# A change to a kernel

A Trainium2 kernel in raw Bass. Each change is traced through the code before it is run; then its result is given, and at the end why.

## The kernel

This version passes the check below.

~~~python
from contextlib import ExitStack
from math import prod
import concourse.bass as bass
from concourse import mybir
F32 = mybir.dt.float32
F32R = mybir.dt.float32r
I32 = mybir.dt.int32
ALU = mybir.AluOpType
ACT = mybir.ActivationFunctionType
AX_X = mybir.AxisListType.X
P = 128
BANK = 512
NEG_INF = -1e30
XQ = {1: 0, 2: 1, 7: 2, 6: 3, 4: 4, 5: 5, 3: 6}
WQ = {1: 0, 2: 1, 3: 2, 5: 3, 7: 4, 6: 5, 4: 6}
NP = 7
def cond_resid_kernel(nc, x, fside, shared_gate, prompt_type, Wg, Wu, Wd, Sg, Su, Sd, W1, b1, v, out):
    B, S, D = x.shape
    E, _, F = Wg.shape
    A = W1.shape[1]
    KD = D // P
    NT = S // BANK
    NJ = S // P
    NEXP = E + 1
    FT = F // P
    CHUNK = 4
    PAIR = 2
    LAG = 2
    HB = LAG + 1
    RING = 6
    RAWS = 2
    JB = BANK // D
    NB = NJ // JB
    PIECE = 2
    XA = D + 1
    uses, groups = [], []
    for e in range(E):
        for c in range(FT // CHUNK):
            n0 = len(uses)
            for f in range(CHUNK):
                uses.append((e, c * CHUNK + f))
            for b in range(B):
                for f in range(CHUNK):
                    groups.append((b, n0 + f, f == 0, f == CHUNK - 1))
    n0 = len(uses)
    for f in (*range(FT), *range(FT - RING)):
        uses.append((E, f))
    for b in range(B):
        for f in range(FT):
            groups.append((b, n0 + f + b * (FT - RING), f == 0, f == FT - 1))
    NU, NG = len(uses), len(groups)
    final_group = [max(i for i, g in enumerate(groups) if g[1] == n) for n in range(NU)]
    first_group = [min(i for i, g in enumerate(groups) if g[1] == n) for n in range(NU)]
    first_of_b = [min(i for i, g in enumerate(groups) if g[0] == b) for b in range(B)]
    round_at = {}
    for n in range(2, NU):
        at = n - 2
        if n >= CHUNK:
            at = max(first_group[n] - 7 + n % CHUNK, max(round_at) + 1)
        if n >= RING:
            at = max(at, final_group[n - RING])
        assert at <= first_group[n] - 2 and at not in round_at
        round_at[at] = n
    end_of_b = [max(i for i, g in enumerate(groups) if g[0] == b) for b in range(B)]
    acc_before = [sum(g[3] for g in groups[:i]) for i in range(NG)]
    acc_of_b = [acc_before[end_of_b[b]] + 1 for b in range(B)]
    x_dram = x.rearrange("b (h j p) d -> b h p j d", p=P, j=PIECE)
    out_dram = out.rearrange("b (h j p) d -> b h p j d", p=P, j=PIECE)
    with ExitStack() as ctx:
        base = (nc.sbuf_base + 511) // 512 * 512
        cursor = [base]
        def place(name, shape, dt, offset):
            return nc.alloc_sbuf_tensor_at(name, shape, dt, offset=offset)
        def sb(name, shape, dt=F32):
            offset = cursor[0]
            cursor[0] += (prod(shape[1:]) * 4 + 31) // 32 * 32
            return place(name, shape, dt, offset)
        def bank(name):
            return ctx.enter_context(nc.psum_tensor(name, [P, BANK], F32))
        def sem(name):
            return ctx.enter_context(nc.semaphore(name))
        xT = sb("xT", [P, B, KD, S])
        l1_at = []
        xs_hi, xs_lo = [], []
        for b in range(B):
            l1_at.append(cursor[0])
            xs_hi.append(sb(f"xs_hi{b}", [P, NP, BANK], F32R))
            xs_lo.append(sb(f"xs_lo{b}", [P, NP, BANK], F32R))
            cursor[0] = l1_at[b] + 5 * S * 4 + (NJ * XA * 4 + 511) // 512 * 512 + S * 4
        s_tmp = [place(f"s_tmp{n}", [P, BANK], F32, l1_at[n // 2] + (2 * NP + n % 2) * BANK * 4) for n in range(4)]
        raw = sb("raw", [P, RAWS, 8, PAIR * P])
        raw_d = sb("raw_d", [P, RAWS, PAIR, D])
        wd_hi = sb("wd_hi", [P, RING, D], F32R)
        wd_lo = sb("wd_lo", [P, RING, D], F32R)
        wq_hi = sb("wq_hi", [P, RING // 2, NP, P], F32R)
        wq_lo = sb("wq_lo", [P, RING // 2, NP, P], F32R)
        x_at = cursor[0]
        wq_hi2 = sb("wq_hi2", [P, RING // 2, NP, P], F32R)
        wq_lo2 = sb("wq_lo2", [P, RING // 2, NP, P], F32R)
        x_nat = place("x_nat", [P, B, NJ, D], F32, x_at)
        silu0 = sb("silu0", [P, 2, BANK])
        silu1 = sb("silu1", [P, BANK])
        p7_sb = sb("p7_sb", [P, BANK])
        v_part = sb("v_part", [P, BANK])
        gate1 = sb("gate1", [P, BANK])
        up1 = sb("up1", [P, BANK])
        blank = place("blank", [P, BANK], F32R, cursor[0])
        h1 = sb("h1", [P, BANK])
        h_hi = [sb(f"h_hi{t}", [P, HB, BANK], F32R) for t in range(NT)]
        h_lo = [sb(f"h_lo{t}", [P, HB, BANK], F32R) for t in range(NT)]
        probs = sb("probs", [P, B, E])
        sg = sb("sg", [P, B])
        sg_rest = sb("sg_rest", [P, B])
        gates = sb("gates", [P, B, NEXP])
        ptype_i = sb("ptype_i", [P, B], I32)
        ptype = sb("ptype", [P, B])
        is_pre = sb("is_pre", [P, B])
        is_post = sb("is_post", [P, B])
        w_before = sb("w_before", [P, B])
        w_after = sb("w_after", [P, B])
        w_self = sb("w_self", [P, B])
        f_before = sb("f_before", [P, B])
        f_after = sb("f_after", [P, B])
        f_self = sb("f_self", [P, B])
        W1_sb = sb("W1_sb", [P, KD, A])
        b1_sb = sb("b1_sb", [A, 1])
        v_sb = sb("v_sb", [A, 1])
        v_rep = sb("v_rep", [A, P])
        ones = sb("ones", [P, P])
        zero = sb("zero", [P, 1])
        warm = sb("warm", [P, 1])
        ident = sb("ident", [P, P])
        before = sb("before", [P, P])
        after = sb("after", [P, P])
        eye = sb("eye", [P, NJ, NJ])
        pos_i = sb("pos_i", [P, NJ], I32)
        pos = sb("pos", [P, NJ])
        blk_before = sb("blk_before", [NJ, NJ])
        blk_after = sb("blk_after", [NJ, NJ])
        mask = sb("mask", [P, B, P])
        mask_part = sb("mask_part", [P, P])
        blk_mask = sb("blk_mask", [NJ, B, NJ])
        blk_part = sb("blk_part", [NJ, NJ])
        cnt_rest = sb("cnt_rest", [P, B])
        cnt_slope = sb("cnt_slope", [P, B])
        cnt = sb("cnt", [P, B, NJ])
        score_col = sb("score_col", [P, B, NJ])
        blk_max = sb("blk_max", [P, B, NJ])
        blk_max_diag = sb("blk_max_diag", [NJ, B, NJ])
        blk_max_col = sb("blk_max_col", [NJ, B])
        e_blk = sb("e_blk", [P, B, NJ])
        e_diag = sb("e_diag", [P, B, NJ, NJ])
        blk_sum = sb("blk_sum", [NJ, B, D + 1])
        den = sb("den", [P, B, NJ])
        rden = sb("rden", [P, B, NJ])
        assert cursor[0] <= nc.sbuf_usable_end
        score, score_self, max_before, qmax, attnT, carry, x1, probT = [], [], [], [], [], [], [], []
        for b in range(B):
            at = l1_at[b]
            for name, where in (("score", score), ("score_self", score_self), ("max_before", max_before),
                                ("qmax", qmax)):
                where.append(place(f"{name}{b}", [P, S], F32, at))
                at += S * 4
            attnT.append(place(f"attnT{b}", [A, S], F32, at))
            at += S * 4
            carry.append(place(f"carry{b}", [NJ, S], F32, at))
            at += S * 4
            x1.append(place(f"x1_{b}", [P, NJ, XA], F32, at))
            probT.append(score_self[b][:].rearrange("p (j q) -> p j q", q=P))
        acc = [[bank(f"acc{d}{t}") for t in range(NT)] for d in range(KD)]
        g_ps = bank("g_ps")
        e_ps = bank("e_ps")
        v_ps = [bank(f"v_ps{i}") for i in range(2)]
        x_loaded = [[sem(f"x_loaded{b}{i}") for i in range(NJ // PIECE)] for b in range(B)]
        gates_loaded = sem("gates_loaded")
        l1_loaded = sem("l1_loaded")
        ones_ready = sem("ones_ready")
        blank_ready = sem("blank_ready")
        warm_done = sem("warm_done")
        ident_ready = sem("ident_ready")
        const_step = sem("const_step")
        gate_step = sem("gate_step")
        xT_done = sem("xT_done")
        xT_copied = sem("xT_copied")
        xT_own = sem("xT_own")
        s_done = [sem(f"s_done{b}") for b in range(B)]
        xs_own = sem("xs_own")
        xs_hi_done = [sem(f"xs_hi_done{b}") for b in range(B)]
        xs_split = [sem(f"xs_split{b}") for b in range(B)]
        staged = [sem(f"staged{s}") for s in range(RAWS)]
        t_step = sem("t_step")
        gu0_hi_done = sem("gu0_hi_done")
        gu0_split = sem("gu0_split")
        gu_hi_done = sem("gu_hi_done")
        gu_split = sem("gu_split")
        d_hi_done = sem("d_hi_done")
        d_split = sem("d_split")
        p_done = {q: sem(f"p{q}_done") for q in range(1, NP + 1)}
        seeded = sem("seeded")
        silu0_done = sem("silu0_done")
        p7_copied = sem("p7_copied")
        v_copied = sem("v_copied")
        gate1_done = sem("gate1_done")
        up1_done = sem("up1_done")
        silu1_done = sem("silu1_done")
        h_done = [sem(f"h_done{t}") for t in range(NT)]
        h_hi_done = [sem(f"h_hi_done{t}") for t in range(NT)]
        h_split = [sem(f"h_split{t}") for t in range(NT)]
        down_done = [sem(f"down_done{t}") for t in range(NT)]
        acc_read = [sem(f"acc_read{t}") for t in range(NT)]
        attn_done = sem("attn_done")
        tanh_done = sem("tanh_done")
        x1_done = sem("x1_done")
        x1_copied = sem("x1_copied")
        x1_ones = sem("x1_ones")
        score_done = sem("score_done")
        score_copied = sem("score_copied")
        self_copied = sem("self_copied")
        col_done = sem("col_done")
        col_ready = sem("col_ready")
        dve_l1 = sem("dve_l1")
        e_done = sem("e_done")
        carry_arg = sem("carry_arg")
        carry_done = sem("carry_done")
        prob_done = sem("prob_done")
        sum_done = sem("sum_done")
        sum_copied = sem("sum_copied")
        pool_done = sem("pool_done")
        out_done = sem("out_done")
        stored = sem("stored")
        DVE_L1 = {}
        def dve_steps(b, *names):
            for name in names:
                DVE_L1[name, b] = len(DVE_L1) + 1
        HEAD = 2
        dve_steps(0, "colprod", "before0", "after0", "before", "after", "max1", "qmax", "parg",
                  "blkmax", "diag", "blkcol", "earg", "ediag")
        dve_steps(0, *(f"{n}{j}" for j in range(HEAD) for n in ("den", "rden")))
        dve_steps(1, "blkmax", "diag", "blkcol", "earg", "before0", "after0", "before", "after", "ediag",
                  "max1", "qmax", "parg")
        dve_steps(0, *(f"{n}{j}" for j in range(HEAD, NJ) for n in ("den", "rden")))
        dve_steps(1, *(f"{n}{j}" for j in range(NJ) for n in ("den", "rden")))
        L1_AT = end_of_b[0] + LAG + 1
        ATTN = [e_ps, g_ps]
        X1 = [[e_ps, g_ps], [g_ps, e_ps]]
        SCORE = [[e_ps, g_ps], [acc[d][NT - 1] for d in range(KD)]]
        COL = e_ps[:, 0:NJ]
        SUM = [ps[0:NJ, 0:D + 1] for ps in (v_ps[0], acc[0][NT - 1])]
        POOLED = [v_ps[1], v_ps[0], *(acc[d][0] for d in range(KD))]
        def weights(n):
            hi, lo = (wq_hi, wq_lo) if n % RING < RING // 2 else (wq_hi2, wq_lo2)
            return hi[:, n % RING % (RING // 2)], lo[:, n % RING % (RING // 2)]
        CONST_STEPS = 2 + 2 + 1 + 1 + 1 + 7 + 3 + 3 + B * (2 + 4 + 3 + 2)
        SQ = {7: 0, 5: 1, 6: 2, 3: 3}
        BLOCK = {1: (0, 0), 2: (0, 1), 4: (1, 1)}
        ROUNDED = ((1, 2, 4, 7, 6, 5, 3), tuple(XQ))
        def x_source(b, q):
            if q in SQ:
                return s_tmp[SQ[q]][:]
            t, k = BLOCK[q]
            return xT[:, b, k, t * BANK:(t + 1) * BANK] if b else acc[k][t][:]
        def h_of(t, i):
            return h1[:] if t else v_ps[i % 2][:]
        block = ctx.enter_context(nc.Block())
        def load_pair(queue, m):
            e, f = uses[m * PAIR]
            g, u, d = (Wg[e], Wu[e], Wd[e]) if e < E else (Sg, Su, Sd)
            s, cols = m % RAWS, slice(f * P, (f + PAIR) * P)
            queue.dma_start(raw[:, s, 1:3, :],
                            g[:, cols].rearrange("(k p) f -> p k f", p=P)).then_inc(staged[s], 16)
            queue.dma_start(raw[:, s, 0:4:3, :],
                            u[:, cols].rearrange("(k p) f -> p k f", p=P)).then_inc(staged[s], 16)
            queue.dma_start(raw_d[:, s, :, :],
                            d[cols, :].rearrange("(j p) d -> p j d", p=P)).then_inc(staged[s], 16)
        @block.sync
        def _(sp):
            def load_x(b, t):
                n = NJ // PIECE // NT
                for i in range(t * n, (t + 1) * n):
                    sp.dma_start(x_nat[:, b, i * PIECE:(i + 1) * PIECE, :], x_dram[b, i]).then_inc(x_loaded[b][i], 16)
            for t in range(NT):
                load_x(0, t)
            load_pair(sp, 1)
            for t in range(NT):
                load_x(1, t)
            sp.dma_start(ptype_i[:], prompt_type.unsqueeze(0).broadcast_to([P, B])).then_inc(l1_loaded, 16)
            sp.dma_start(W1_sb[:], W1.rearrange("(k p) a -> p k a", p=P)).then_inc(l1_loaded, 16)
            sp.dma_start(b1_sb[:], b1.unsqueeze(1)).then_inc(l1_loaded, 16)
            sp.dma_start(v_sb[:], v.unsqueeze(1)).then_inc(l1_loaded, 16)
            for m in range(RAWS, NU // PAIR):
                sp.wait_ge(d_split, (m - RAWS + 1) * PAIR)
                load_pair(sp, m)
            for b in range(B):
                for i in range(NJ // PIECE):
                    sp.wait_ge(out_done, b * NJ + (i + 1) * PIECE)
                    sp.dma_start(out_dram[b, i], x_nat[:, b, i * PIECE:(i + 1) * PIECE, :]).then_inc(stored, 16)
            sp.wait_ge(stored, 16 * B * NJ // PIECE)
        @block.gpsimd
        def _(pool):
            steps = [0]
            t_steps = [0]
            def const(ins):
                steps[0] += 1
                ins.then_inc(const_step, 1)
                pool.wait_ge(const_step, steps[0])
            def t_made(ins):
                t_steps[0] += 1
                ins.then_inc(t_step, 1)
                pool.wait_ge(t_step, t_steps[0])
            nc.gpsimd.memset(zero[:], 0.0).then_inc(ones_ready, 1)
            nc.gpsimd.memset(ones[:], 1.0).then_inc(ones_ready, 1)
            pool.wait_ge(ones_ready, 2)
            nc.gpsimd.affine_select(out=ident[:], in_=ones[:], compare_op=ALU.is_equal, fill=0.0, base=0,
                                    pattern=[[1, P]], channel_multiplier=-1).then_inc(ident_ready, 1)
            def split(src, hi, lo, n, hi_done, hi_count, lo_done):
                nc.gpsimd.tensor_tensor(hi, src, zero[:, 0:1].unsqueeze(2).broadcast_to([P, n, P]),
                                        ALU.add).then_inc(hi_done, 1)
                pool.wait_ge(hi_done, hi_count)
                nc.gpsimd.tensor_tensor(lo, src, hi.bitcast(F32), ALU.subtract).then_inc(lo_done, 1)
            def combine(s, cols):
                w = raw[:, s, :, cols]
                n = cols.stop - cols.start
                t_made(nc.gpsimd.tensor_tensor(w[:, 4:6, :], w[:, 1:4:2, :],
                                               w[:, 0:1, :].broadcast_to([P, 2, n]), ALU.subtract))
                t_made(nc.gpsimd.tensor_tensor(w[:, 6, :], w[:, 3, :], w[:, 4, :], ALU.add))
                t_made(nc.gpsimd.tensor_tensor(w[:, 7, :], w[:, 2, :], w[:, 6, :], ALU.subtract))
            def split_d(n):
                s, j = n // PAIR % RAWS, n % PAIR
                if n >= RING:
                    pool.wait_ge(down_done[1], final_group[n - RING] + 1)
                nc.gpsimd.tensor_tensor(wd_hi[:, n % RING, :], raw_d[:, s, j, :], zero[:, 0:1].broadcast_to([P, D]),
                                        ALU.add).then_inc(d_hi_done, 1)
                pool.wait_ge(d_hi_done, n + 1)
                nc.gpsimd.tensor_tensor(wd_lo[:, n % RING, :], raw_d[:, s, j, :], wd_hi[:, n % RING, :].bitcast(F32),
                                        ALU.subtract).then_inc(d_split, 1)
            def split_tile(n):
                s, j = n // PAIR % RAWS, n % PAIR
                cols = slice(j * P, (j + 1) * P)
                hi, lo = weights(n)
                w = raw[:, s, :, cols]
                if j == 0:
                    pool.wait_ge(staged[s], (n // PAIR // RAWS + 1) * 3 * 16)
                if n == 0:
                    split(w[:, 1:3, :], hi[:, 0:2, :], lo[:, 0:2, :], 2, gu0_hi_done, 1, gu0_split)
                    combine(s, cols)
                    split(w[:, 3:8, :], hi[:, 2:NP, :], lo[:, 2:NP, :], NP - 2, gu_hi_done, 1, gu_split)
                else:
                    if n == 1:
                        combine(s, cols)
                    elif j == 0:
                        combine(s, slice(0, PAIR * P))
                    pool.wait_ge(gu_hi_done, n + 1)
                    nc.gpsimd.tensor_tensor(lo, w[:, 1:8, :], hi.bitcast(F32), ALU.subtract).then_inc(gu_split, 1)
                split_d(n)
            def constants():
                for m, sign in ((before, 1), (after, -1)):
                    const(nc.gpsimd.affine_select(out=m[:], in_=ones[:], compare_op=ALU.is_gt, fill=0.0, base=0,
                                                  pattern=[[sign, P]], channel_multiplier=-sign))
                for m, sign in ((blk_before, 1), (blk_after, -1)):
                    const(nc.gpsimd.affine_select(out=m[:], in_=ones[0:NJ, 0:NJ], compare_op=ALU.is_gt, fill=0.0,
                                                  base=0, pattern=[[sign, NJ]], channel_multiplier=-sign))
                const(nc.gpsimd.affine_select(out=eye[:], in_=ones[:, 0:NJ * NJ].rearrange("p (i j) -> p i j", j=NJ),
                                              compare_op=ALU.is_equal, fill=0.0, base=0,
                                              pattern=[[1, NJ], [-1, NJ]], channel_multiplier=0))
                const(nc.gpsimd.iota(pos_i[:], pattern=[[P, NJ]], base=0, channel_multiplier=1))
                const(nc.gpsimd.tensor_copy(pos[:], pos_i[:]))
            def flags():
                pool.wait_ge(l1_loaded, 4 * 16)
                const(nc.gpsimd.tensor_scalar(v_rep[:], ones[0:A, :], v_sb[:, 0:1], None, ALU.mult))
                const(nc.gpsimd.tensor_copy(ptype[:], ptype_i[:]))
                const(nc.gpsimd.tensor_scalar(is_pre[:], ptype[:], 0.0, None, ALU.is_equal))
                const(nc.gpsimd.tensor_scalar(is_post[:], ptype[:], 1.0, None, ALU.is_equal))
                const(nc.gpsimd.tensor_scalar(w_before[:], is_post[:], -1.0, 1.0, ALU.mult, ALU.add))
                const(nc.gpsimd.tensor_scalar(w_after[:], is_pre[:], -1.0, 1.0, ALU.mult, ALU.add))
                const(nc.gpsimd.tensor_tensor(w_self[:], is_pre[:], is_post[:], ALU.add))
                for flag, w in ((f_before, w_before), (f_after, w_after), (f_self, w_self)):
                    const(nc.gpsimd.tensor_scalar(flag[:], w[:], 1.0, -NEG_INF, ALU.subtract, ALU.mult))
                const(nc.gpsimd.tensor_tensor(cnt_slope[:], w_before[:], w_after[:], ALU.subtract))
                const(nc.gpsimd.tensor_scalar(cnt_rest[:], w_after[:], float(S - 1), None, ALU.mult))
                const(nc.gpsimd.tensor_tensor(cnt_rest[:], cnt_rest[:], w_self[:], ALU.add))
            def masks(b):
                one = slice(b, b + 1)
                const(nc.gpsimd.tensor_scalar(cnt[:, b, :], pos[:], cnt_slope[:, one], cnt_rest[:, one],
                                              ALU.mult, ALU.add))
                const(nc.gpsimd.tensor_scalar(mask[:, b, :], ident[:], w_self[:, one], None, ALU.mult))
                for m, w in ((before, w_before), (after, w_after)):
                    const(nc.gpsimd.tensor_scalar(mask_part[:], m[:], w[:, one], None, ALU.mult))
                    const(nc.gpsimd.tensor_tensor(mask[:, b, :], mask[:, b, :], mask_part[:], ALU.add))
                const(nc.gpsimd.tensor_scalar(blk_mask[:, b, :], blk_before[:], w_before[0:NJ, one], None, ALU.mult))
                const(nc.gpsimd.tensor_scalar(blk_part[:], blk_after[:], w_after[0:NJ, one], None, ALU.mult))
                const(nc.gpsimd.tensor_tensor(blk_mask[:, b, :], blk_mask[:, b, :], blk_part[:], ALU.add))
                for m in (mask[:, b, :], blk_mask[:, b, :]):
                    const(nc.gpsimd.tensor_scalar(m, m, 1.0, -NEG_INF, ALU.subtract, ALU.mult))
            EXTRA = {12: constants, 16: flags, 20: lambda: masks(0), 24: lambda: masks(1)}
            for n in range(NU):
                if n in EXTRA:
                    EXTRA[n]()
                split_tile(n)
            assert steps[0] == CONST_STEPS
            for b in range(B):
                pool.wait_ge(p_done[3], end_of_b[b] + 1)
                nc.gpsimd.memset(x1[b][:, :, D:XA], 1.0).then_inc(x1_ones, 1)
                pool.wait_ge(dve_l1, DVE_L1["qmax", b])
                nc.gpsimd.tensor_tensor(carry[b][:].rearrange("i (j p) -> i j p", p=P),
                                        blk_mask[:, b, :].unsqueeze(2).broadcast_to([NJ, NJ, P]),
                                        qmax[b][0:NJ, :].rearrange("i (j p) -> i j p", p=P),
                                        ALU.subtract).then_inc(carry_arg, 1)
        @block.scalar
        def _(act):
            load_pair(act, 0)
            act.dma_start(probs[:], fside.unsqueeze(0).broadcast_to([P, B, E])).then_inc(gates_loaded, 16)
            act.dma_start(sg[:], shared_gate.unsqueeze(0).broadcast_to([P, B])).then_inc(gates_loaded, 16)
            act.wait_ge(ones_ready, 2)
            nc.scalar.activation(warm[:], zero[:], ACT.Silu).then_inc(warm_done, 1)
            def copy_xT(b, *blocks):
                for t, k in blocks:
                    act.wait_ge(xT_done, (b * NT + t) * KD + k + 1)
                    nc.scalar.activation(xT[:, b, k, t * BANK:(t + 1) * BANK], acc[k][t][:],
                                         ACT.Copy).then_inc(xT_copied, 1)
            def round_x(b, q):
                if q in SQ:
                    act.wait_ge(s_done[b], SQ[q] + 1)
                elif b == 0:
                    act.wait_ge(xT_done, BLOCK[q][0] * KD + BLOCK[q][1] + 1)
                nc.scalar.activation(xs_hi[b][:, XQ[q], :], x_source(b, q), ACT.Copy).then_inc(xs_hi_done[b], 1)
            def round_w(n):
                act.wait_ge(t_step, 3 * (n // PAIR + 2 if n >= PAIR else n + 1))
                if n >= RING:
                    act.wait_ge(p_done[3], final_group[n - RING] + 1)
                elif n >= RING // 2:
                    act.wait_ge(xT_done, B * KD * NT)
                s, j = n // PAIR % RAWS, n % PAIR
                nc.scalar.activation(weights(n)[0], raw[:, s, 1:8, j * P:(j + 1) * P], ACT.Copy).then_inc(gu_hi_done, 1)
            def seed(i):
                act.wait_ge(p_done[1], i + 1)
                if i >= 2:
                    act.wait_ge(h_split[0], i - 1)
                nc.scalar.activation(v_ps[i % 2][:], g_ps[:], ACT.Copy).then_inc(seeded, 1)
            def gate_first(i):
                act.wait_ge(p_done[2], i + 1)
                if i >= 2:
                    act.wait_ge(h_done[0], i - 1)
                nc.scalar.activation(silu0[:, i % 2, :], g_ps[:], ACT.Silu).then_inc(silu0_done, 1)
            def keep_p7(i):
                act.wait_ge(p_done[7], i + 1)
                if i:
                    act.wait_ge(up1_done, i)
                nc.scalar.activation(p7_sb[:], e_ps[:], ACT.Copy).then_inc(p7_copied, 1)
            def keep_v(i):
                act.wait_ge(p_done[6], i + 1)
                if i:
                    act.wait_ge(gate1_done, i)
                nc.scalar.activation(v_part[:], v_ps[i % 2][:], ACT.Copy).then_inc(v_copied, 1)
            def gate_second(i):
                act.wait_ge(gate1_done, i + 1)
                if i:
                    act.wait_ge(h_done[1], i)
                nc.scalar.activation(silu1[:], gate1[:], ACT.Silu).then_inc(silu1_done, 1)
            def round_h(t, i):
                act.wait_ge(h_done[t], i + 1)
                if i >= HB:
                    act.wait_ge(down_done[t], i - HB + 1)
                nc.scalar.activation(h_hi[t][:, i % HB, :], h_of(t, i), ACT.Copy).then_inc(h_hi_done[t], 1)
            def tanh(b, t):
                act.wait_ge(attn_done, b * NT + t + 1)
                nc.scalar.activation(attnT[b][:, t * BANK:(t + 1) * BANK], ATTN[t][0:A, :], ACT.Tanh,
                                     bias=b1_sb[:, 0:1]).then_inc(tanh_done, 1)
            def copy_score(b, t):
                act.wait_ge(score_done, b * NT + t + 1)
                nc.scalar.activation(score[b][:, t * BANK:(t + 1) * BANK], SCORE[b][t][:],
                                     ACT.Copy).then_inc(score_copied, 1)
            def copy_self(b, t):
                nc.scalar.activation(score_self[b][:, t * BANK:(t + 1) * BANK], SCORE[b][t][:], ACT.Identity,
                                     bias=f_self[:, b:b + 1]).then_inc(self_copied, 1)
            def copy_col(b):
                act.wait_ge(col_done, 1)
                nc.scalar.activation(score_col[:, b, :], COL, ACT.Copy).then_inc(col_ready, 1)
            def copy_x1(b, *banks):
                for n in banks:
                    act.wait_ge(x1_done, b * NB + n + 1)
                    nc.scalar.activation(x1[b][:, n * JB:(n + 1) * JB, 0:D],
                                         X1[b][n % 2][:].rearrange("p (j d) -> p j d", d=D),
                                         ACT.Copy).then_inc(x1_copied, 1)
            def exp_blocks(b):
                act.wait_ge(dve_l1, DVE_L1["earg", b])
                nc.scalar.activation(e_blk[:, b, :], e_blk[:, b, :], ACT.Exp).then_inc(e_done, 1)
            def copy_sum(b):
                act.wait_ge(sum_done, b + 1)
                nc.scalar.activation(blk_sum[:, b, :], SUM[b], ACT.Copy).then_inc(sum_copied, 1)
            def exp_carry(b):
                act.wait_ge(carry_arg, b + 1)
                act.wait_ge(dve_l1, DVE_L1["blkcol", b])
                nc.scalar.activation(carry[b][:], carry[b][:], ACT.Exp,
                                     bias=blk_max_col[:, b:b + 1]).then_inc(carry_done, 1)
            def exp_probs(b, blocks):
                act.wait_ge(dve_l1, DVE_L1["parg", b])
                act.wait_ge(col_ready, b + 1)
                for j in blocks:
                    nc.scalar.activation(probT[b][:, j, :], probT[b][:, j, :], ACT.Exp,
                                         bias=score_col[:, b, j:j + 1]).then_inc(prob_done, 1)
            def first_bank(k):
                if k == 0:
                    tanh(0, 0)
                elif k == 1:
                    copy_score(0, 0)
                    copy_self(0, 0)
                elif k in (2, 3):
                    copy_x1(0, 2 * (k - 2))
            def second_bank(k):
                if k == 0:
                    tanh(0, 1)
                elif k == 1:
                    copy_score(0, 1)
                    copy_self(0, 1)
                elif k in (2, 3):
                    copy_x1(0, 2 * (k - 2) + 1)
            for q in (1, 2, 4):
                round_x(0, q)
                copy_xT(0, BLOCK[q])
            round_x(0, 7)
            seed(0)
            for q in (6, 5, 3):
                round_x(0, q)
            gate_first(0)
            keep_p7(0)
            keep_v(0)
            round_w(1)
            copy_xT(1, (0, 0), (0, 1), (1, 0), (1, 1))
            ROUND_X1 = {1: (1, 2, 7), 2: (6, 4, 5), 3: (3,)}
            for i in range(NG):
                if i + 1 < NG:
                    seed(i + 1)
                gate_second(i)
                if i + 1 < NG:
                    gate_first(i + 1)
                round_h(1, i)
                first_bank(i - L1_AT)
                if i + 1 < NG:
                    keep_p7(i + 1)
                round_h(0, i)
                if i + 1 < NG:
                    keep_v(i + 1)
                if i in round_at:
                    round_w(round_at[i])
                for q in ROUND_X1.get(i, ()):
                    round_x(1, q)
                second_bank(i - L1_AT)
            exp_blocks(0)
            exp_carry(0)
            exp_probs(0, range(NJ))
            copy_sum(0)
            for t in range(NT):
                tanh(1, t)
            for t in range(NT):
                copy_score(1, t)
            for t in range(NT):
                copy_self(1, t)
            copy_x1(1, 0)
            copy_col(1)
            copy_x1(1, 1, 2, 3)
            exp_blocks(1)
            copy_sum(1)
            exp_probs(1, range(HEAD))
            exp_carry(1)
            exp_probs(1, range(HEAD, NJ))
        @block.vector
        def _(dve):
            nc.vector.memset(blank[:].bitcast(F32), 0.0).then_inc(blank_ready, 1)
            def half_of(b, t, k):
                return xT[:, b, k, t * BANK:(t + 1) * BANK]
            def combine_x(b, q):
                a11, a12, a21, a22 = (half_of(b, t, k) for t in range(NT) for k in range(KD))
                if b == 0:
                    a12, a21 = acc[1][0][:], acc[0][1][:]
                s1n, s2 = s_tmp[SQ[5]][:], s_tmp[SQ[6]][:]
                dst = s_tmp[SQ[q]][:]
                if b:
                    dve.wait_ge(xs_split[0], NP)
                if q == 7:
                    ins = nc.vector.tensor_tensor(dst, a11, a21, ALU.subtract)
                elif q == 5:
                    ins = nc.vector.scalar_tensor_tensor(out=dst, in0=a21, scalar=-1.0, in1=a22,
                                                         op0=ALU.mult, op1=ALU.subtract)
                elif q == 6:
                    dve.wait_ge(s_done[b], SQ[5] + 1)
                    ins = nc.vector.scalar_tensor_tensor(out=dst, in0=s1n, scalar=-1.0,
                                                         in1=acc[0][0][:] if b == 0 else a11,
                                                         op0=ALU.mult, op1=ALU.subtract)
                else:
                    dve.wait_ge(s_done[b], SQ[6] + 1)
                    ins = nc.vector.tensor_tensor(dst, a12, s2, ALU.subtract)
                ins.then_inc(s_done[b], 1)
            def rest_x(b, q):
                dve.wait_ge(xs_hi_done[b], ROUNDED[b].index(q) + 1)
                if b == 0 and q in BLOCK:
                    dve.wait_ge(xT_copied, tuple(BLOCK).index(q) + 1)
                nc.vector.tensor_tensor(xs_lo[b][:, XQ[q], :], x_source(b, q),
                                        xs_hi[b][:, XQ[q], :].bitcast(F32), ALU.subtract).then_inc(xs_split[b], 1)
            rest_x(0, 1)
            dve.wait_ge(xT_done, KD + 1)
            combine_x(0, 7)
            rest_x(0, 2)
            dve.wait_ge(xT_copied, 3)
            combine_x(0, 5)
            nc.vector.tensor_copy(half_of(0, 1, 0), acc[0][1][:]).then_inc(xT_own, 1)
            combine_x(0, 6)
            rest_x(0, 7)
            combine_x(0, 3)
            for q in (6, 4, 5, 3):
                rest_x(0, q)
            dve.wait_ge(gates_loaded, 2 * 16)
            nc.vector.tensor_scalar(sg_rest[:], sg[:], -1.0, 1.0, ALU.mult, ALU.add).then_inc(gate_step, 1)
            dve.wait_ge(gate_step, 1)
            for b in range(B):
                nc.vector.tensor_scalar(gates[:, b, 0:E], probs[:, b, :], sg_rest[:, b:b + 1], None,
                                        ALU.mult).then_inc(gate_step, 1)
                nc.vector.tensor_copy(gates[:, b, E:NEXP], sg[:, b:b + 1]).then_inc(gate_step, 1)
            dve.wait_ge(gate_step, 1 + 2 * B)
            COMBINE_X1 = {0: (7, 5), 1: (6, 3)}
            REST_X1 = {1: (1, 2, 7), 2: (6, 4, 5), 3: (3,)}
            def gate_of(i):
                b, n = groups[i][:2]
                e = uses[n][0]
                return gates[:, b, e:e + 1]
            def second_gate(i):
                dve.wait_ge(p_done[4], i + 1)
                dve.wait_ge(v_copied, i + 1)
                if i:
                    dve.wait_ge(silu1_done, i)
                nc.vector.tensor_tensor(gate1[:], e_ps[:], v_part[:], ALU.add).then_inc(gate1_done, 1)
            def second_up(i):
                dve.wait_ge(p_done[5], i + 1)
                dve.wait_ge(p7_copied, i + 1)
                nc.vector.tensor_tensor(up1[:], v_ps[i % 2][:], p7_sb[:], ALU.add).then_inc(up1_done, 1)
            def hidden_second(i):
                dve.wait_ge(silu1_done, i + 1)
                dve.wait_ge(up1_done, i + 1)
                if i:
                    dve.wait_ge(h_split[1], i)
                nc.vector.scalar_tensor_tensor(out=h1[:], in0=silu1[:], scalar=gate_of(i), in1=up1[:],
                                               op0=ALU.mult, op1=ALU.mult).then_inc(h_done[1], 1)
            def hidden_first(i):
                dve.wait_ge(silu0_done, i + 1)
                dve.wait_ge(p_done[3], i + 1)
                nc.vector.scalar_tensor_tensor(out=v_ps[i % 2][:], in0=silu0[:, i % 2, :], scalar=gate_of(i),
                                               in1=v_ps[i % 2][:], op0=ALU.mult, op1=ALU.mult).then_inc(h_done[0], 1)
            def rest_h(t, i):
                dve.wait_ge(h_hi_done[t], i + 1)
                nc.vector.tensor_tensor(h_lo[t][:, i % HB, :], h_of(t, i), h_hi[t][:, i % HB, :].bitcast(F32),
                                        ALU.subtract).then_inc(h_split[t], 1)
            def add_acc(t, i):
                b = groups[i][0]
                half = slice(t * BANK, (t + 1) * BANK)
                dve.wait_ge(down_done[t], i + 1)
                for d in range(KD):
                    nc.vector.tensor_tensor(xT[:, b, d, half], acc[d][t][:], xT[:, b, d, half],
                                            ALU.add).then_inc(acc_read[t], 1)
            counted = [0]
            def step_done(name, b, ins):
                counted[0] += 1
                assert DVE_L1[name, b] == counted[0], (name, b)
                ins.then_inc(dve_l1, 1)
            def after_step(name, b):
                dve.wait_ge(dve_l1, DVE_L1[name, b])
            def max_ends(b):
                if b == 0:
                    dve.wait_ge(col_ready, 1)
                step_done("before0", b, nc.vector.memset(max_before[b][:, 0:1], NEG_INF))
                step_done("after0", b, nc.vector.memset(qmax[b][:, S - 1:S], NEG_INF))
            def max_scan_before(b):
                sc = score[b]
                dve.wait_ge(score_copied, NT * (b + 1))
                if b == 0:
                    dve.wait_ge(col_ready, 1)
                step_done("before", b, nc.vector.tensor_tensor_scan(
                    max_before[b][:, 1:S], sc[:, 0:S - 1], sc[:, 0:S - 1], NEG_INF, ALU.max, ALU.max))
            def max_scan_after(b):
                sc = score[b]
                step_done("after", b, nc.vector.tensor_tensor_scan(
                    qmax[b][:, S - 2::-1], sc[:, S - 1:0:-1], sc[:, S - 1:0:-1], NEG_INF, ALU.max, ALU.max))
            def max_join_before(b):
                after_step("before", b)
                dve.wait_ge(self_copied, NT * (b + 1))
                step_done("max1", b, nc.vector.scalar_tensor_tensor(
                    out=score_self[b][:], in0=max_before[b][:], scalar=f_before[:, b:b + 1],
                    in1=score_self[b][:], op0=ALU.add, op1=ALU.max))
            def max_join_after(b):
                after_step("max1", b)
                step_done("qmax", b, nc.vector.scalar_tensor_tensor(
                    out=qmax[b][:], in0=qmax[b][:], scalar=f_after[:, b:b + 1],
                    in1=score_self[b][:], op0=ALU.add, op1=ALU.max))
            def prob_args(b):
                after_step("qmax", b)
                step_done("parg", b, nc.vector.tensor_tensor(
                    probT[b], mask[:, b, :].unsqueeze(1).broadcast_to([P, NJ, P]),
                    qmax[b][:].rearrange("p (j q) -> p j q", q=P), ALU.subtract))
            def block_maxima(b):
                dve.wait_ge(score_copied, NT * (b + 1))
                step_done("blkmax", b, nc.vector.tensor_reduce(
                    blk_max[:, b, :], score[b][:].rearrange("p (j l) -> p j l", l=P), AX_X, ALU.max))
                after_step("blkmax", b)
                step_done("diag", b, nc.vector.tensor_tensor(
                    blk_max_diag[:, b, :], blk_max[0:NJ, b, :], ident[0:NJ, 0:NJ], ALU.mult))
                after_step("diag", b)
                step_done("blkcol", b, nc.vector.tensor_reduce(
                    blk_max_col[:, b:b + 1], blk_max_diag[:, b, :], AX_X, ALU.add))
                dve.wait_ge(col_ready, b + 1)
                step_done("earg", b, nc.vector.tensor_tensor(
                    e_blk[:, b, :], score_col[:, b, :], blk_max[:, b, :], ALU.subtract))
            def score_columns(b):
                products = max_before[b][:].rearrange("p (j l) -> p j l", l=P)
                dve.wait_ge(score_copied, NT * (b + 1))
                step_done("colprod", b, nc.vector.tensor_tensor(
                    products, score[b][:].rearrange("p (j l) -> p j l", l=P),
                    ident[:].unsqueeze(1).broadcast_to([P, NJ, P]), ALU.mult))
                after_step("colprod", b)
                nc.vector.tensor_reduce(score_col[:, b, :], products, AX_X, ALU.add).then_inc(col_ready, 1)
            def block_weights(b):
                dve.wait_ge(e_done, b + 1)
                step_done("ediag", b, nc.vector.tensor_tensor(
                    e_diag[:, b], e_blk[:, b, :].unsqueeze(2).broadcast_to([P, NJ, NJ]), eye[:], ALU.mult))
            def finish(b, blocks):
                for j in blocks:
                    ps = POOLED[j % len(POOLED)]
                    dve.wait_ge(pool_done, b * NJ + j + 1)
                    step_done(f"den{j}", b, nc.vector.tensor_tensor(den[:, b, j:j + 1], ps[:, D:D + 1],
                                                                    cnt[:, b, j:j + 1], ALU.mult))
                    after_step(f"den{j}", b)
                    step_done(f"rden{j}", b, nc.vector.reciprocal(rden[:, b, j:j + 1], den[:, b, j:j + 1]))
                    after_step(f"rden{j}", b)
                    nc.vector.scalar_tensor_tensor(out=x_nat[:, b, j, :], in0=ps[:, 0:D],
                                                   scalar=rden[:, b, j:j + 1], in1=x1[b][:, j, 0:D],
                                                   op0=ALU.mult, op1=ALU.add).then_inc(out_done, 1)
            def second_layer(k):
                if k == 2:
                    dve.wait_ge(const_step, CONST_STEPS)
                    score_columns(0)
                    max_ends(0)
                elif k == 3:
                    max_scan_before(0)
                elif k == 4:
                    max_scan_after(0)
                elif k == 5:
                    max_join_before(0)
                    max_join_after(0)
                    prob_args(0)
                    block_maxima(0)
            for i in range(NG):
                second_gate(i)
                second_up(i)
                second_layer(i - L1_AT)
                if i > LAG and groups[i - LAG - 1][3]:
                    add_acc(1, i - LAG - 1)
                hidden_second(i)
                if i >= LAG and groups[i - LAG][3]:
                    add_acc(0, i - LAG)
                hidden_first(i)
                rest_h(1, i)
                rest_h(0, i)
                if i == 0:
                    dve.wait_ge(xT_copied, len(BLOCK) + KD * NT)
                for q in COMBINE_X1.get(i, ()):
                    combine_x(1, q)
                for q in REST_X1.get(i, ()):
                    rest_x(1, q)
            block_weights(0)
            add_acc(0, NG - 1)
            add_acc(1, NG - 1)
            finish(0, range(HEAD))
            block_maxima(1)
            max_ends(1)
            max_scan_before(1)
            max_scan_after(1)
            block_weights(1)
            max_join_before(1)
            max_join_after(1)
            prob_args(1)
            finish(0, range(HEAD, NJ))
            finish(1, range(NJ))
        @block.tensor
        def _(pe):
            def transpose_x(b, *halves):
                n = NJ // NT
                for t in halves:
                    for k in range(KD):
                        for j in range(n):
                            if k == 0 and j % PIECE == 0:
                                pe.wait_ge(x_loaded[b][(t * n + j) // PIECE], 16)
                            mm = nc.tensor.transpose(acc[k][t][:, j * P:(j + 1) * P],
                                                     x_nat[:, b, t * n + j, k * P:(k + 1) * P], ident[:])
                        mm.then_inc(xT_done, 1)
            def keep_busy(n):
                for k in range(n):
                    nc.tensor.matmul(v_ps[k % 2][:], blank[:, 0:P], blank[:], start=True, stop=True)
            def three_pass(ps, w_hi, w_lo, a_hi, a_lo, start, stop):
                nc.tensor.matmul(ps, w_hi, a_hi, start=start, stop=False, skip_group_check=True)
                nc.tensor.matmul(ps, w_lo, a_hi, start=False, stop=False, skip_group_check=True)
                return nc.tensor.matmul(ps, w_hi, a_lo, start=False, stop=stop, skip_group_check=True)
            def product(q, i, ps, start):
                b, n = groups[i][:2]
                if i == first_of_b[b]:
                    pe.wait_ge(xs_split[b], XQ[q] + 1)
                hi, lo = weights(n)
                three_pass(ps[:], hi[:, WQ[q], :], lo[:, WQ[q], :], xs_hi[b][:, XQ[q], :], xs_lo[b][:, XQ[q], :],
                           start, True).then_inc(p_done[q], 1)
            def gate_start(i):
                n = groups[i][1]
                if n == 0 and i == 0:
                    pe.wait_ge(gu0_split, 1)
                elif i == first_group[n]:
                    pe.wait_ge(gu_split, n + 1)
                if i:
                    pe.wait_ge(silu0_done, i)
                if i - 2 in bank_users:
                    pe.wait_ge(*bank_users[i - 2][1])
                product(1, i, g_ps, True)
            def gate_end(i):
                pe.wait_ge(seeded, i + 1)
                product(2, i, g_ps, False)
            def p7(i):
                if i == 0:
                    pe.wait_ge(gu_split, 1)
                else:
                    pe.wait_ge(gate1_done, i)
                if i - 1 in bank_users:
                    pe.wait_ge(*bank_users[i - 1][0])
                product(7, i, e_ps, True)
            def p6(i):
                product(6, i, v_ps[i % 2], False)
            def p4(i):
                pe.wait_ge(p7_copied, i + 1)
                product(4, i, e_ps, False)
            def p5(i):
                pe.wait_ge(v_copied, i + 1)
                product(5, i, v_ps[i % 2], False)
            def p3(i):
                pe.wait_ge(up1_done, i + 1)
                product(3, i, v_ps[i % 2], False)
            def down(t, i):
                b, n, first, end = groups[i]
                if i == first_group[n]:
                    pe.wait_ge(d_split, n + 1)
                if first and acc_before[i]:
                    pe.wait_ge(acc_read[t], KD * acc_before[i])
                elif first:
                    pe.wait_ge(xT_copied, len(BLOCK) + KD * NT)
                pe.wait_ge(h_split[t], i + 1)
                for d in range(KD):
                    cols = slice(d * P, (d + 1) * P)
                    mm = three_pass(acc[d][t][:], wd_hi[:, n % RING, cols], wd_lo[:, n % RING, cols],
                                    h_hi[t][:, i % HB, :], h_lo[t][:, i % HB, :], first, end)
                mm.then_inc(down_done[t], 1)
            def attn(b, t):
                pe.wait_ge(acc_read[t], KD * acc_of_b[b])
                for k in range(KD):
                    mm = nc.tensor.matmul(ATTN[t][0:A, :], W1_sb[:, k, :],
                                          xT[:, b, k, t * BANK:(t + 1) * BANK], start=k == 0, stop=k == KD - 1)
                mm.then_inc(attn_done, 1)
            def score_row(b, t):
                pe.wait_ge(tanh_done, b * NT + t + 1)
                nc.tensor.matmul(SCORE[b][t][:], v_rep[:], attnT[b][:, t * BANK:(t + 1) * BANK],
                                 start=True, stop=True).then_inc(score_done, 1)
            def score_cols(b):
                for j in range(NJ):
                    mm = nc.tensor.matmul(COL[:, j:j + 1], attnT[b][:, j * P:(j + 1) * P], v_sb[:, 0:1],
                                          start=True, stop=True)
                mm.then_inc(col_done, 1)
            def transpose_x1(b, *banks):
                for n in banks:
                    if n >= 2:
                        pe.wait_ge(x1_copied, b * NB + n - 1)
                    for j in range(JB):
                        for k in range(KD):
                            tok = (n * JB + j) * P
                            mm = nc.tensor.transpose(X1[b][n % 2][:, j * D + k * P:j * D + (k + 1) * P],
                                                     xT[:, b, k, tok:tok + P], ident[:])
                    mm.then_inc(x1_done, 1)
            def block_sums(b):
                pe.wait_ge(dve_l1, DVE_L1["ediag", b])
                pe.wait_ge(x1_copied, NB * (b + 1))
                pe.wait_ge(x1_ones, b + 1)
                for j in range(NJ):
                    mm = nc.tensor.matmul(SUM[b], e_diag[:, b, j, :], x1[b][:, j, 0:D + 1],
                                          start=j == 0, stop=j == NJ - 1)
                mm.then_inc(sum_done, 1)
            def pooled(b, blocks):
                for j in blocks:
                    n = b * NJ + j
                    if n >= len(POOLED):
                        pe.wait_ge(out_done, n - len(POOLED) + 1)
                    pe.wait_ge(prob_done, n + 1)
                    nc.tensor.matmul(POOLED[j % len(POOLED)][:, 0:D + 1], probT[b][:, j, :], x1[b][:, j, 0:D + 1],
                                     start=True, stop=False)
                pe.wait_ge(sum_copied, b + 1)
                pe.wait_ge(carry_done, b + 1)
                for j in blocks:
                    nc.tensor.matmul(POOLED[j % len(POOLED)][:, 0:D + 1], carry[b][:, j * P:(j + 1) * P],
                                     blk_sum[:, b, :], start=False, stop=True).then_inc(pool_done, 1)
            bank_users = {L1_AT: ((tanh_done, 1), (tanh_done, 2)),
                          L1_AT + 1: ((self_copied, 1), (self_copied, 2)),
                          L1_AT + 2: ((x1_copied, 1), (x1_copied, 2)),
                          L1_AT + 3: ((x1_copied, 3), (x1_copied, 4))}
            def first_bank(k):
                if k in range(4):
                    pe.wait_ge(gate1_done, L1_AT + k + 1)
                if k == 0:
                    attn(0, 0)
                elif k == 1:
                    score_row(0, 0)
                elif k in (2, 3):
                    transpose_x1(0, 2 * (k - 2))
            def second_bank(k):
                if k in range(4):
                    pe.wait_ge(silu0_done, L1_AT + k + 2)
                if k == 0:
                    attn(0, 1)
                elif k == 1:
                    score_row(0, 1)
                elif k in (2, 3):
                    transpose_x1(0, 2 * (k - 2) + 1)
            pe.wait_ge(blank_ready, 1)
            keep_busy(12)
            pe.wait_ge(ident_ready, 1)
            transpose_x(0, *range(NT))
            keep_busy(4)
            gate_start(0)
            gate_end(0)
            p7(0)
            p6(0)
            pe.wait_ge(xs_split[0], NP)
            pe.wait_ge(xT_own, 1)
            transpose_x(1, *range(NT))
            for i in range(NG):
                if i == L1_AT:
                    pe.wait_ge(const_step, CONST_STEPS)
                p4(i)
                if i + 1 < NG:
                    gate_start(i + 1)
                p5(i)
                if i >= LAG:
                    down(0, i - LAG)
                first_bank(i - L1_AT)
                if i + 1 < NG:
                    gate_end(i + 1)
                p3(i)
                if i + 1 < NG:
                    p7(i + 1)
                    p6(i + 1)
                if i >= LAG:
                    down(1, i - LAG)
                second_bank(i - L1_AT)
            for t in range(NT):
                down(t, NG - LAG)
            block_sums(0)
            for t in range(NT):
                down(t, NG - 1)
            pe.wait_ge(sum_copied, 1)
            pe.wait_ge(h_done[0], NG)
            pooled(0, range(HEAD))
            for t in range(NT):
                attn(1, t)
            pooled(0, range(HEAD, HEAD + 1))
            for t in range(NT):
                score_row(1, t)
            transpose_x1(1, 0)
            score_cols(1)
            pooled(0, range(HEAD + 1, len(POOLED)))
            pe.wait_ge(col_ready, 2)
            transpose_x1(1, 1, 2, 3)
            pooled(0, range(len(POOLED), len(POOLED) + HEAD))
            pe.wait_ge(self_copied, B * NT)
            block_sums(1)
            pooled(0, range(len(POOLED) + HEAD, NJ))
            for j in range(0, NJ, HEAD):
                pooled(1, range(j, j + HEAD))
_INS = ["x", "fside_Bx8_0", "condB_sharedgateprob", "itok_B_0_2", "L0_cond_Wg", "L0_cond_Wu", "L0_cond_Wd",
        "L0_cond_Sg", "L0_cond_Su", "L0_cond_Sd", "L1_cond_W1", "L1_cond_b1", "L1_cond_v"]
def kernel(**inputs):
    import numpy as np
    import concourse.bacc as bacc
    from concourse.bass_utils import run_bass_kernel_spmd
    nc = bacc.Bacc("TRN2", target_bir_lowering=False, num_devices=1)
    arrays, args = {}, []
    for name in _INS:
        a = np.ascontiguousarray(inputs[name])
        arrays[f"in_{name}"] = a
        args.append(nc.dram_tensor(f"in_{name}", a.shape, mybir.dt.from_np(a.dtype), kind="ExternalInput").ap())
    args.append(nc.dram_tensor("out_x", inputs["x"].shape, F32, kind="ExternalOutput").ap())
    cond_resid_kernel(nc, *args)
    return run_bass_kernel_spmd(nc, [arrays], core_ids=[0]).results[0]["out_x"]
~~~

## The check

Each version is built for the chip and then run in the instruction-level simulator with its race detector on. The run must end, and the outputs must be finite and agree with the reference within bounds. A version can fail by a data race, a semaphore race, a deadlock, NaN or inf, wrong values, a read of memory that it has not written, or a refusal by the build. The simulator fills memory that was never written with NaN and refuses most reads of bytes that still belong to an earlier tile. The race detector takes semaphore waits and drains, with what follows from them, as order. Queue order serves between TensorE's matmuls and transposes, except in the row-tile case below; on another engine it does not order a compute instruction's write after an earlier compute instruction's read, whatever the distance. It also counts as data races, when nothing orders them, two engines on one PSUM bank and 32-partition quadrant, reads included; two matmuls from different row tiles of one tiling mode into one bank and quadrant; and two Pool instructions in which different Q7 cores both read or both write the same 16 partitions, the cores being counted from each operand's start partition. A wait on an engine's compute instruction covers its earlier compute instructions. Most reads of SBUF or PSUM bytes last written under another tensor's name are refused, padding included.

## Change 1, to the kernel above

~~~diff
--- before.py
+++ after.py
@@ -289,6 +289,7 @@
             sp.dma_start(v_sb[:], v.unsqueeze(1)).then_inc(l1_loaded, 16)
             for m in range(RAWS, NU // PAIR):
                 sp.wait_ge(d_split, (m - RAWS + 1) * PAIR)
+                sp.wait_ge(gu_split, (m - RAWS + 1) * PAIR)
                 load_pair(sp, m)
             for b in range(B):
                 for i in range(NJ // PIECE):
@@ -349,8 +350,6 @@
                         combine(s, cols)
                     elif j == 0:
                         combine(s, slice(0, PAIR * P))
-                    pool.wait_ge(gu_hi_done, n + 1)
-                    nc.gpsimd.tensor_tensor(lo, w[:, 1:8, :], hi.bitcast(F32), ALU.subtract).then_inc(gu_split, 1)
                 split_d(n)
             def constants():
                 for m, sign in ((before, 1), (after, -1)):
@@ -618,6 +617,13 @@
             dve.wait_ge(gate_step, 1 + 2 * B)
             COMBINE_X1 = {0: (7, 5), 1: (6, 3)}
             REST_X1 = {1: (1, 2, 7), 2: (6, 4, 5), 3: (3,)}
+            def rest_w(n):
+                dve.wait_ge(gu_hi_done, n + 1)
+                hi, lo = weights(n)
+                s, j = n // PAIR % RAWS, n % PAIR
+                nc.vector.tensor_tensor(lo, raw[:, s, 1:8, j * P:(j + 1) * P], hi.bitcast(F32),
+                                        ALU.subtract).then_inc(gu_split, 1)
+            rest_w(1)
             def gate_of(i):
                 b, n = groups[i][:2]
                 e = uses[n][0]
@@ -747,6 +753,8 @@
                     block_maxima(0)
             for i in range(NG):
                 second_gate(i)
+                if i - 1 in round_at:
+                    rest_w(round_at[i - 1])
                 second_up(i)
                 second_layer(i - L1_AT)
                 if i > LAG and groups[i - LAG - 1][3]:
~~~

### Trace

1. The hunks in order.
   - SP: before `load_pair(sp, m)`, an extra wait `gu_split >= (m - RAWS + 1) * PAIR`.
   - Pool `split_tile`: for n >= 1, the wait on `gu_hi_done` and the subtract into `lo` go.
   - DVE: new `rest_w(n)` (reads `raw[:, s, 1:8]` and hi, writes lo, increments `gu_split`), and one call `rest_w(1)` before the loop.
   - DVE loop: after `second_gate(i)`, `rest_w(round_at[i - 1])`.

2. Operands. `lo` is [P,7,128] F32R, `raw[:, s, 1:8, cols]` is [P,7,128] F32, and hi is bitcast to F32. All are SBUF at partition 0, so DVE has no quadrant mismatch. `weights`, `round_at` and `raw` are outer names. This is legal.

3. Is every tile covered once? n=0 stays in Pool's `split`, n=1 is explicit, and n>=2 comes from `round_at`. Taking FT as at least 8, the schedule begins 0:2, 1:3, 2:4, 3:5, 5:6, 7:7, 9:8. The assert gives `at <= first_group[n] - 2`, so at+1 is at most NG-2 and the loop reaches every one. The keys increase strictly, so `gu_split` reaches n+1 exactly when tile n is done.

4. Can two incrementers of `gu_split` confuse `gu_split >= 1` in `p7(0)`? Pool gives 1. DVE gives 2 after `gu_hi_done >= 2`, whose second increment is ACT's `round_w(1)`, behind `t_step >= 6`. Those t_steps are Pool instructions after the n=0 lo subtract, and a wait on an engine covers its earlier instructions. So 1 precedes 2. `gu_hi_done >= 1` on Pool is met by Pool's own increment for the same reason.

5. Does `raw` get overwritten under a DVE or ACT read? Pair m reuses the slot of pair m-2, tiles 2m-4 and 2m-3. The new SP wait asks for 2m-2, which is the count after tile 2m-3. For m=2 it asks for 2: tiles 0 (Pool) and 1 (DVE). DVE's subtract waits on ACT's rounding, so ACT's read is covered too. Pool's `combine` writes channels 4..7 only after `staged[s]` for that load, hence after the same wait. The removed Pool wait on `gu_hi_done` is replaced by this chain.

6. Does DVE see finished `raw` data? DMA -> `staged` on Pool -> `t_step` -> ACT -> `gu_hi_done` -> DVE. For n=2 ACT waits for 9 and for n=4 for 12, which cover the whole pair's combine.

7. Overwrite of lo: n=6 reuses slot 0. ACT waits `p_done[3] >= final_group[0] + 1` = 5 before rounding, and DVE follows ACT, so PE's reads of old lo are over. For n=3..5, lo2 overlays `x_nat`; ACT's `xT_done >= 8` covers the transposes. At the end `finish` writes `x_nat` after `pool_done`, following all PE products.

8. Does the DVE wait form a cycle? In DVE trip i, `second_gate(i)` already needed `v_copied >= i+1`, given by ACT's `keep_v(i)`, immediately before `round_w(round_at[i-1])`. That round needs `p_done[3]` no later than p3(i-1), before p4(i) on PE: done. Its `t_step` needs Pool past `split_d(n-1)` at most, hence a down product. For n=11, at=15, that is `down(1, 12)`, issued in PE trip 14. The down products it needs take h values from earlier DVE trips.

9. Does the SP wait close a loop? `round_w(n)` needs the load of pair n//2, which needs lo of tile n-3 or earlier. Keys increase, so that `rest_w` sits in DVE trip at-2 or earlier. For n=6 (at=5) tile 3 is handled in trip 2. For n=4 (at=2) the load needs `rest_w(1)`, before the loop.

10. Does PE wait too early? `gate_start(first_group[n])` runs in PE trip first_group-1, after p4 of that trip; DVE's `rest_w` is in that trip or an earlier one, and needs only p4. No cycle. Before the loop, `rest_w(1)` needs ACT's `keep_v(0)`, which needs p6(0). That uses `xs_split[0]`, already issued by DVE above, and n=0 weights from Pool. `xT_own` also comes earlier.

11. Did others rely on Pool's old pace? `wd` slots keep `down_done[1]`, and `raw_d` keeps `d_split`. The constants are awaited through `const_step`, the `x1` memset keeps `p_done[3]`, and the `carry` subtract keeps its wait on `dve_l1`, so these do not rely on Pool's old pace.

12. Weighing: the riskiest access is DVE's read of `raw` against the next load; `sp.wait_ge(gu_split, (m - RAWS + 1) * PAIR)` closes it with the exact count. The cycle checks found none. The forecast is a pass.

Verdict before the run: it passes the check (chance of passing: 92 in 100).

### Result

The version passed the check. It also gave the right result on a Trainium2 chip.

## Why change 1 passed

A near version deadlocked:

~~~text
DeadlockException: Deadlock detected!
simulate(): machine quiescent with 8 timeline(s) still parked — deadlock:
  Core 0: PE waits for DVE, DVE waits for PE.
  Core 0: PE is stuck at I-7624 (EventSemaphore, just before kernel.py:804): gu_split (Sem132) is 2 and must be >= 3. DVE I-4435 (TensorTensor, kernel.py:624) would add 1, but comes 7 instructions after I-4423, where DVE is stuck; 71 more instructions would add to it.
  Core 0: DVE is stuck at I-4423 (EventSemaphore, just before kernel.py:640): p5_done (Sem139) is 1 and must be >= 2. PE I-7631 (Matmult, kernel.py:806) would add 1, but comes 6 instructions after I-7624, where PE is stuck; 142 more instructions would add to it.
[cut]
~~~

From that version to this one:

~~~diff
--- before.py
+++ after.py
@@ -754,4 +754,6 @@
             for i in range(NG):
                 second_gate(i)
+                if i - 1 in round_at:
+                    rest_w(round_at[i - 1])
                 second_up(i)
                 second_layer(i - L1_AT)
@@ -763,6 +765,4 @@
                 hidden_first(i)
                 rest_h(1, i)
-                if i - 1 in round_at:
-                    rest_w(round_at[i - 1])
                 rest_h(0, i)
                 if i == 0:
~~~

The tightest place is tile 2, with tile 3 as tight one trip later. `round_at[0]` is 2 and `first_group[2]` is 2, so PE issues `gate_start(2)` in trip 1, between `p4(1)` and `p5(1)`, and it waits for `gu_split >= 3`. DVE must supply that third increment before anything that needs `p5(1)`. In this version `rest_w(round_at[i - 1])` stands after `second_gate(i)`, which needs `p4(1)`, and before `second_up(i)`, which needs `p5(1)`. Its other input comes from ACT's `round_w(2)`, which stands directly behind `keep_v(1)`; `second_gate(1)` needs that copy already.

The near version issued `rest_w` between `rest_h(1, i)` and `rest_h(0, i)`. Its message shows PE with `gu_split` at 2, needing 3, while DVE waits for `p5_done` of 2 and has 1. That wait is in `second_up(1)`. The missing increment, I-4435, is behind it on DVE, and the matmul that raises p5, I-7631, is behind PE's stuck wait. The rule comes from the code's in-order streams and the message.

Moving the subtract to DVE also puts SP's reload outside Pool's ordering. `sp.wait_ge(gu_split, (m - RAWS + 1) * PAIR)` covers tile 2m-3's read of `raw` before pair m overwrites the slot.

The trace in hindsight. The forecast was right. Step 10 decided it: `rest_w` "needs only p4", while `gate_start` comes after p4 of the same trip at the earliest. The numbers hold: tile 2 is served in DVE trip 1 and `gate_start(2)` is in PE trip 1.

Step 4 is false in "Those t_steps are Pool instructions after the n=0 lo subtract". Of the six, the first three come from tile 0's `combine`, before the subtract that raises `gu_split`; only the fourth to sixth, from tile 1, come after. The wait for 6 still gives the order.

Step 3 takes FT as at least 8, a shape that is not printed. The pass settles the cycle checks of steps 8 to 10 and the reload race of step 5 for the checker. The chip gave the right result too.

To carry over. When work that feeds a PE wait moves to another engine's in-order stream, find the earliest trip whose PE wait needs it. Check that the work stands before every wait on that engine that a later PE instruction must satisfy.
